# A change to a kernel

A Trainium2 kernel in raw Bass. Each change is traced through the code before it is run; then its result is given, and at the end why.

## The inputs

The reference program's inputs, by name, type and shape:

~~~text
x: float32 [4, 512, 128]
ctx_1024: float32 [4, 77, 128]
L0_xattn_Wq: float32 [128, 128]
L0_xattn_bq: float32 [128]
L0_xattn_Wk: float32 [128, 128]
L0_xattn_bk: float32 [128]
L0_xattn_Wv: float32 [128, 128]
L0_xattn_bv: float32 [128]
L0_xattn_Wo: float32 [128, 128]
L0_xattn_bo: float32 [128]
L0_ffn_w_router: float32 [8, 128]
L0_ffn_Wg: float32 [8, 256, 128]
L0_ffn_Wu: float32 [8, 256, 128]
L0_ffn_Wd: float32 [8, 128, 256]
L0_ffn_sg: float32 [256, 128]
L0_ffn_su: float32 [256, 128]
L0_ffn_sd: float32 [128, 256]
L1_attn_W_qkv: float32 [384, 128]
L1_xattn_ln_media_w: float32 [128]
L1_xattn_ln_media_b: float32 [128]
L1_xattn_ln_lat_w: float32 [128]
L1_xattn_ln_lat_b: float32 [128]
L1_xattn_Wq: float32 [128, 1024]
L1_xattn_bq: float32 [1024]
L1_xattn_Wkv: float32 [128, 2048]
L1_xattn_bkv: float32 [2048]
L1_xattn_Wout: float32 [1024, 128]
L1_xattn_bout: float32 [128]
L1_ffn_cn_w1: float32 [128, 128]
L1_ffn_cn_b1: float32 [128]
L1_ffn_cn_w2: float32 [128, 64]
L1_ffn_cn_b2: float32 [64]
L1_ffn_cn_w3: float32 [64, 32]
L1_ffn_cn_b3: float32 [32]
L1_ffn_cn_w4: float32 [32, 1]
L1_ffn_cn_b4: float32 [1]
L1_ffn_gc_w1: float32 [128, 64]
L1_ffn_gc_b1: float32 [64]
L1_ffn_gc_w2: float32 [64, 32]
L1_ffn_gc_b2: float32 [32]
L1_ffn_gc_w3: float32 [32, 1]
L1_ffn_gc_b3: float32 [1]
L1_ffn_adaptive_range: float32 [1]
~~~

## The kernel

This version passes the check below. Parts that the changes do not touch are left out, as marked.

~~~python
from contextlib import ExitStack
import concourse.bass as bass
from concourse import mybir
F32 = mybir.dt.float32
F32R = mybir.dt.float32r
U32 = mybir.dt.uint32
ACT = mybir.ActivationFunctionType
ALU = mybir.AluOpType
AX = mybir.AxisListType
P = 128
B, S, D = 4, 512, 128
NT = S // P
# ... lines 13 to 21 left out
KEYS_PAD = KEYS + 1
KB = (KEYS + P - 1) // P
E, HID = 8, 256
EXPERTS = E + 1
HB = HID // P
CYCLES = 3
# ... lines 28 to 38 left out
LN_KEYS = ([("A", b) for b in range(B)] + [("media", 0)] + [("B", b) for b in range(B)]
           + [("C", 0), ("C", 1), ("D", 0), ("lat", 0), ("C", 2), ("C", 3)] + D_NORMS
           + [("E", b) for b in range(B)] + [("F", b) for b in range(B)])
LN = {key: n for n, key in enumerate(LN_KEYS)}
# ... lines 43 to 84 left out
def coupling_order(c):
    if c == 0:
        return ["in0", "in1", "in2", "last", "mid0", "in3", "gn0", "low0", "mid1", "gn1", "tw0", "tw1", "gn2", "th0", "low1", "tw2", "tw3", "th1"]
# ... lines 88 to 91 left out
def lane_a_tasks():
    t = [("xT", "A", b) for b in range(B)] + [("rb", 0), ("ctxT",)] + [("rb", b) for b in range(1, B)]
    t += [("xT", "B", 0), ("qT0", 0)]
    for tt in range(TILES):
        t += [("pT", tt, g) for g in range(3)]
        for kind, b in between0(tt):
            t += {"cT": [("cT", b)], "x": [("xT", "B", b)], "q": [("qT0", b)], "media": [("mediaT",)], "xC": [("xT", "C", b)]}.get(kind, [])
    t += [("xT", "C", B - 2), ("cT", B - 1), ("xT", "C", B - 1)]
    for b in range(B - 1):
        t += [("xT", "D", b)] + [("qkv", b, i) for i in range(NT)]
        if b == 1:
            t += [("qT", 0)]
    t += [("latT", 0), ("xT", "D", B - 1)] + [("qkv", B - 1, i) for i in range(NT)] + [("qT", 1)]
    t += [("xT", "F", b) for b in range(B - 1)]
    for c in range(CYCLES):
        for step in coupling_order(c):
            kind, n = step[:-1], step[-1]
            if step == "last":
                t += [("xT", "F", B - 1)]
# ... lines 111 to 115 left out
def lane_v_tasks():
# ... lines 117 to 123 left out
    for e_all in range(B * EXPERTS):
        t += [("down", e_all // EXPERTS, e_all % EXPERTS)]
        if e_all == LAST_ROUTER:
            t += [("router", B - 1)]
        if e_all == BIAS_ROW:
            t += [("cb1",)]
        if e_all == KV0_AT:
# ... lines 131 to 137 stand in the diff
STEPS = PAIRS
MAX_UNITS = {0: [0], 1: [1, 2], 2: [3, 4], 3: [5, 6], 4: [7], 5: [8, 9]}
SCALE_STEP, SOFT_EXP_STEP, SOFT_LN_STEP, KV_STEPS = (0, 4), (0, 7), (1, 7), {(1, 8): 2, (2, 8): 3}
OD_STEPS = {(0, 8): (1, 0), (0, 9): (1, 1), (2, 9): (2, 0), (3, 9): (2, 1), (5, 9): (3, 0), (6, 9): (3, 1)}
LAT_STEPS = {1: 1, 4: 2, 7: 3}
NORM_AT = ((0, 6), (0, 8), (0, 9), (1, 6))
NORM_STEPS = {(p + pair, slot): (i, b) for p, b in LAT_STEPS.items() for i, (pair, slot) in enumerate(NORM_AT)}
# ... lines 145 to 175 left out
PROLOGUE = [("Q", 0), ("K", 0), ("Kt", 0), ("input",), ("scale",), ("V", 0, 0), ("max", 0), ("max", 1), ("qkv",), ("V", 0, 2), ("max", 2),
            ("max", 3), ("V", 0, 4), ("max", 4), ("max", 5), ("Q", 1), ("V", 0, 6), ("max", 6), ("max", 7), ("squares",), ("roots",),
            ("V", 0, 8), ("max", 8), ("max", 9), ("c", 0), ("K", 1), ("turn", 1), ("kv", 1), ("Kt", 1)]
NO_PROJ = ("max", "scale", "input", "qkv", "turn", "squares", "roots")
# ... lines 180 to 187 left out
def decoder(nc, x, ctx, wq0, bq0, wk0, bk0, wv0, bv0, wo0, bo0, w_router, w_g, w_u, w_d, s_g, s_u, s_d, w_qkv,
# ... lines 189 to 191 left out
    with es:
        def sb(name, shape, dt=F32):
            return es.enter_context(nc.sbuf_tensor(name, shape, dt))
        def sem(name):
            return es.enter_context(nc.semaphore(name))
# ... lines 197 to 202 left out
        Y = sb("Y", [P, B, NT, D])
# ... lines 204 to 206 left out
        REG = sb("REG", [P, 6400])
# ... lines 208 to 211 left out
        st = sb("st", [P, 2, NT, 6])
        mv = sb("mv", [P, len(LN), NT, 2])
        ve = sb("ve", [P, len(LN), NT])
        rs = sb("rs", [P, len(LN), NT])
        ident = sb("ident", [P, P])
# ... lines 217 to 222 left out
        iota = sb("iota", [P, E])
# ... lines 224 to 229 left out
        wrT = sb("wrT", [P, E])
# ... lines 231 to 248 left out
        lg = sb("lg", [P, B, NT, E])
        top = sb("top", [P, B, NT, E])
        topi = sb("topi", [P, B, NT, E], U32)
        topf = sb("topf", [P, B, NT, 2])
        dl = sb("dl", [P, B, NT])
        etop = sb("etop", [P, B, NT])
        wtop = sb("wtop", [P, B, 2, NT])
        eq = sb("eq", [P, 2, NT, E])
        comb = sb("comb", [P, B, NT, E])
        kse = sb("kse", [P, B])
        gsum = sb("gsum", [P, B])
        gact1, gact2 = sb("gact1", [64, B]), sb("gact2", [32, B])
# ... lines 261 to 266 stand in the diff
        KA = [[sb(f"KA{r}{h}", [P, KEYS_PAD], F32R) for h in range(2)] for r in range(3)]
        QB = [[sb(f"QB{r}{h}", [P, S], F32R) for h in range(2)] for r in range(3)]
        KBt = [[sb(f"KB{r}{h}", [P, KEYS_PAD], F32R) for h in range(2)] for r in range(3)]
        mxm = sb("mxm", [P, 2, 2, NT])
        mxt = sb("mxt", [P, 2, 2, NT])
        cmx = sb("cmx", [P, 2, 2, NT])
        crow = sb("crow", [2 * NT, 2, P])
        rden = sb("rden", [P, 2, NT])
# ... lines 275 to 290 left out
        DG = Y[:].rearrange("p b t d -> p b (t d)")
# ... lines 292 to 302 left out
        C0, C0T = Y, XT
# ... lines 304 to 306 left out
        KD = Y
        VXv = vflat[:, 3 * NW:3 * NW + B * NT * (D + 1)].rearrange("p (b t n) -> p b t n", b=B, t=NT)
        SQ = vflat[:, 3 * NW + B * NT * (D + 1):3 * NW + B * NT * (D + 1) + 2 * NT * D].rearrange("p (a t n) -> p a t n", a=2, t=NT)
        NSQ = 2 * NT * NH
        sums_at = 3 * NW + B * NT * (D + 1) + 2 * NT * D
        SSQ = [vflat[:, sums_at + NSQ * b:sums_at + NSQ * b + NSQ] for b in range(B - 1)] + [BIG[:, 6520:6520 + NSQ]]
        QTD = XT
        LAT, LATT = Y, XT
        PX = BIG[:, 0:2048].rearrange("p (r n) -> p r n", r=4)
        CT = BIG[:, 2048:2048 + 2 * NT * P].rearrange("p (r t n) -> p r t n", r=2, t=NT)
# ... lines 317 to 322 stand in the diff
        TH = REG[:, 0:2048].rearrange("p (b n) -> p b n", b=B)
        CP = REG[:, 2048:4096].rearrange("p (b n) -> p b n", b=B)
        PS = es.enter_context(nc.psum_tensor("PS", [P, 8, 512], F32))
        def bank_a(n):
# ... lines 327 to 332 stand in the diff
        ctx_in, w0_in, moe_in, qkv_in, perc_in, cn_in, wkv_in = (sem(n) for n in ("ctx_in", "w0_in", "moe_in", "qkv_in", "perc_in", "cn_in", "wkv_in"))
        consts = sem("consts")
        a_full, a_free, v_full, v_free = (sem(n) for n in ("a_full", "a_free", "v_full", "v_free"))
        var_ready, rstd_ready, x_ready = sem("var_ready"), sem("rstd_ready"), sem("x_ready")
        dve_seq, act_seq = sem("dve_seq"), sem("act_seq")
        sq_ready, ss_ready, rn_ready, diag_ready = (sem(n) for n in ("sq_ready", "ss_ready", "rn_ready", "diag_ready"))
        dots_ready, sim_ready, exp_ready = sem("dots_ready"), sem("sim_ready"), sem("exp_ready")
        xr_ready = sem("xr_ready")
        wide_hi, wide_lo, lathi_ready, latlo_ready, med_ready = (sem(n) for n in ("wide_hi", "wide_lo", "lathi_ready", "latlo_ready", "med_ready"))
        uphi_ready, uplo_ready, xhi_ready, xlo_ready = (sem(n) for n in ("uphi_ready", "uplo_ready", "xhi_ready", "xlo_ready"))
        vbd_in, bv1_ready, setup_done = (sem(n) for n in ("vbd_in", "bv1_ready", "setup_done"))
        vbd_zero = sem("vbd_zero")
        th_full, th_free, th_ready, tw_full, cb_ready = (sem(n) for n in ("th_full", "th_free", "th_ready", "tw_full", "cb_ready"))
        s0_ready, s0_sub, p0_ready = (sem(n) for n in ("s0_ready", "s0_sub", "p0_ready"))
        dl_ready, etop_ready = sem("dl_ready"), sem("etop_ready")
        g_ready, u_ready, silu_ready, h_ready = (sem(n) for n in ("g_ready", "u_ready", "silu_ready", "h_ready"))
        vx_ones, sqq_ready, ssq_ready, lnorm_ready, pow_ready, qkn_ready, spe_ready, sp_ready, kvb_ready = (
            sem(n) for n in ("vx_ones", "sqq_ready", "ssq_ready", "lnorm_ready", "pow_ready", "qkn_ready", "spe_ready", "sp_ready", "kvb_ready"))
        pj_full, pj_free, hi_ready, twin_ready = (sem(n) for n in ("pj_full", "pj_free", "hi_ready", "twin_ready"))
        mu_full, mu_free, cm_ready = (sem(n) for n in ("mu_full", "mu_free", "cm_ready"))
# ... lines 353 to 358 stand in the diff
                + [(MEDT[:], MEDHI[:], MEDLO[:])]
                + [(wkv1s[:, 512 * n:512 * n + 512], WKVHI[:, 512 * n:512 * n + 512], WKVLO[:, 512 * n:512 * n + 512]) for n in range(4)])
        N_CONST = 19
        N_VBD = 16 * len(value_pieces())
        N_POOL = 23
        N_E_OPERANDS = 20
        def xtile(k, b):
            return XS[k][:, NT * b:NT * b + NT, :]
        @block.sync
        def _(sp):
            for b in range(B):
                sp.dma_start(XS["0"][:, NT * b:NT * b + NT, :], x[b].rearrange("(t p) d -> p t d", p=P)).then_inc(x_in[b], 16)
            sp.dma_start(ctx_sb[:], ctx.rearrange("b k d -> k b d")).then_inc(ctx_in, 16)
            for dst, src in ((wq0s, wq0), (wk0s, wk0), (wv0s, wv0), (wo0s, wo0)):
                sp.dma_start(dst[:], src).then_inc(w0_in, 16)
            for n, src in enumerate((bq0, bk0, bv0)):
                sp.dma_start(b0s[:, n:n + 1], src.rearrange("(p a) -> p a", a=1)).then_inc(w0_in, 16)
            sp.dma_start(bo0s[:], bo0.partition_broadcast(P)).then_inc(w0_in, 16)
            ne = HB * E * P
            for dst, src, shared in ((wgT, w_g, s_g), (wuT, w_u, s_u), (wdT, w_d, s_d)):
                flat = dst.rearrange("p k d -> p (k d)")
                sp.dma_start(flat[:, 0:ne], src).then_inc(moe_in, 16)
                sp.dma_start(flat[:, ne:], shared).then_inc(moe_in, 16)
            sp.dma_start(wqkvT[:].rearrange("p k d -> p (k d)"), w_qkv).then_inc(qkv_in, 16)
            sp.dma_start(wrT[:], w_router).then_inc(qkv_in, 16)
            for n, src in enumerate((med_w, med_b, lat_w, lat_b)):
                sp.dma_start(lnw[:, n:n + 1], src.rearrange("(p a) -> p a", a=1)).then_inc(perc_in, 16)
            sp.dma_start(wq1s[:], wq1).then_inc(perc_in, 16)
            sp.dma_start(wout1s[:], wout1).then_inc(perc_in, 16)
            sp.dma_start(b1s[:, 0, :], bq1).then_inc(perc_in, 16)
            sp.dma_start(b1s[:, 1, :], bkv1[:, 0:NHP]).then_inc(perc_in, 16)
            sp.dma_start(b1s[:, 2, :], bkv1[:, NHP:2 * NHP]).then_inc(perc_in, 16)
            sp.dma_start(bout1s[:], bout1.partition_broadcast(P)).then_inc(perc_in, 16)
            sp.wait_ge(consts, N_CONST)
            sp.dma_start(cn3[64:P, 32:64], cw3).then_inc(cn_in, 16)
            for i in range(B):
                if i:
                    sp.dma_start(w4col[32 * i:32 * i + 32, 0:1], cw4).then_inc(cn_in, 16)
                    sp.dma_start(cnb[32 * i:32 * i + 32, 2:3], cb3_.rearrange("(p a) -> p a", a=1)).then_inc(cn_in, 16)
            sp.dma_start(cnb[64:P, 1:2], cb2_.rearrange("(p a) -> p a", a=1)).then_inc(cn_in, 16)
            for dst, src in ((cn1, cw1), (cn2, cw2), (cn3, cw3), (gn1, gw1), (gn2, gw2)):
                sp.dma_start(dst[0:src.shape[0], 0:src.shape[1]], src).then_inc(cn_in, 16)
            sp.dma_start(w4col[0:32, 0:1], cw4).then_inc(cn_in, 16)
            sp.dma_start(w4col[0:32, 1:2], gw3).then_inc(cn_in, 16)
            for n, src in enumerate((cb1_, cb2_, cb3_)):
                sp.dma_start(cnb[0:src.shape[0], n:n + 1], src.rearrange("(p a) -> p a", a=1)).then_inc(cn_in, 16)
            sp.dma_start(cnb[:, 3:4], cb4_.partition_broadcast(P)).then_inc(cn_in, 16)
            for n, src in enumerate((gb1, gb2)):
                sp.dma_start(gnb[0:src.shape[0], n:n + 1], src.rearrange("(p a) -> p a", a=1)).then_inc(cn_in, 16)
            sp.dma_start(gnb[:, 2:3], gb3.partition_broadcast(P)).then_inc(cn_in, 16)
            sp.dma_start(ar1[:], arange.partition_broadcast(P)).then_inc(cn_in, 16)
            sp.wait_ge(v_free, LV["v0",] + 1)
            sp.wait_ge(vbd_zero, 1)
            for h, c, k0, r0, n in value_pieces():
                at = (DH + 1) * (h - chunk_window(c))
                sp.dma_start(VBD[r0:r0 + n, c, :, at:at + DH + 1], v0x[k0:k0 + n, :, h, :]).then_inc(vbd_in, 16)
            sp.wait_ge(u_ready, B * EXPERTS * HB)
            sp.dma_start(wkv1s, wkv1).then_inc(wkv_in, 16)
            for p in range(PAIRS):
                r = p % 3
                sp.wait_ge(pj_free, PJ["c", p] + 1)
                for h in range(2):
# ... lines 421 to 430 stand in the diff
            pool.memset(ones[:], 1.0).then_inc(consts, 1)
            pool.memset(half_neg[:], -0.5).then_inc(consts, 1)
            pool.memset(cnb[:], 0.0).then_inc(consts, 1)
            pool.memset(lnb[:], 0.5 * 11.090354888959125).then_inc(consts, 1)
            for w in (cn2, cn3, cn4):
                pool.memset(w[:], 0.0).then_inc(consts, 1)
            pool.memset(hmask[:], 1.0).then_inc(consts, 1)
            pool.memset(twist[:], 0.0).then_inc(consts, 1)
            pool.memset(v0x[:], 1.0).then_inc(consts, 1)
            pool.iota(topi[:, 0, 0, :], pattern=[[1, E]], base=0, channel_multiplier=0).then_inc(consts, 1)
            pool.wait_ge(consts, 12)
            pool.affine_select(out=ident[:], in_=ident[:], compare_op=ALU.not_equal, fill=1.0, base=0,
# ... lines 443 to 461 left out
            def rstd(key):
                n = LN[key]
                rows = CK if key[0] == "media" else P
                pool.wait_ge(var_ready, n + 1)
                pool.tensor_tensor(rs[0:rows, n, :], ve[0:rows, n, :], half_neg[0:rows, 0:NT], ALU.pow).then_inc(rstd_ready, 1)
# ... lines 467 to 485 left out
            pool.wait_ge(v_free, LV["cb0",] + 1)
            def residual0(b):
                pool.wait_ge(a_full, LA["xT", "B", b] + 1)
                pool.tensor_tensor(xtile("A", b), xtile("A", b), CB0[:].unsqueeze(1).broadcast_to([P, NT, D]), ALU.add).then_inc(xr_ready, 1)
            for b in range(B - 1):
                residual0(b)
            def split_x(b):
                pool.wait_ge(xhi_ready, b + 1)
                pool.wait_ge(v_full, LV["router", b] + 1)
                pool.tensor_tensor(XLO[:, b, :], XT[:, b, :], XHI[:, b % 2, :].bitcast(F32), ALU.subtract).then_inc(xlo_ready, 1)
            def split_w(e):
                pool.wait_ge(uphi_ready, e + 1)
                blocks = slice(HB * e, HB * e + HB)
                pool.tensor_tensor(UPLO[:, :, blocks, :], up_weights[:, :, blocks, :], UPHI[:, :, blocks, :].bitcast(F32),
                                   ALU.subtract).then_inc(uplo_ready, 1)
            def split_wide(n):
                whole, lead, rest = WIDE[n]
                pool.wait_ge(wide_hi, n + 1)
                pool.tensor_tensor(rest, whole, lead.bitcast(F32), ALU.subtract).then_inc(wide_lo, 1)
            def split_lat(b):
                pool.wait_ge(lathi_ready, b + 1)
                pool.tensor_tensor(LATLO[:, b, :], LATT[:, b, :], LATHI[:, b, :].bitcast(F32), ALU.subtract).then_inc(latlo_ready, 1)
# ... lines 508 to 537 left out
            pool.wait_ge(v_full, LV["down", B - 1, E] + 1)
            settled(pool.memset(VXA[:, 0, :, :, DW:DW + 1], 1.0))
            def twins(key):
                kind, p = key
                r = p % 3
                for h in range(2):
                    own, other = slice(DW * h, DW * h + DW), slice(DW * (1 - h), DW * (1 - h) + DW)
                    pool.wait_ge(hi_ready, 6 * p + {"Q": 0, "K": 2, "Kt": 4}[kind] + h + 1)
                    if kind == "Q":
                        dst, src = QB[r][h][own, :], QA[r][h][own, :]
                    elif kind == "K":
                        dst, src = KA[r][h][other, 0:S], KA[r][h][own, 0:S]
                    else:
                        dst, src = KA[r][h][other, S:KEYS_PAD], KA[r][h][own, S:KEYS_PAD]
                    pool.tensor_copy(dst, src.bitcast(F32)).then_inc(twin_ready, 1)
                    pool.wait_ge(twin_ready, 6 * p + {"Q": 0, "K": 2, "Kt": 4}[kind] + h + 1)
            def residual1(b):
                pool.wait_ge(x_ready, LN["lat", b] + 1)
                pool.tensor_tensor(xtile("D", b), xtile("D", b), CB1[:].unsqueeze(1).broadcast_to([P, NT, D]), ALU.add).then_inc(xr_ready, 1)
                pool.wait_ge(xr_ready, B + b + 1)
            def rstd_alone(key):
                rstd(key)
                pool.wait_ge(rstd_ready, LN[key] + 1)
# ... lines 561 to 563 left out
            pool.wait_ge(v_free, LV["cb1",] + 1)
            residual1(0)
            for p in range(STEPS):
                for slot in range(SLOTS):
# ... lines 568 to 578 left out
                        elif slot == 8:
                            residual1(LAT_STEPS[p - 1])
                        elif slot == 9:
                            split_lat(LAT_STEPS[p - 1])
                            pool.wait_ge(latlo_ready, LAT_STEPS[p - 1] + 1)
                    if p % NHP == 1 and p > 1 and slot == 7:
                        rstd_alone(("E", p // NHP - 1))
# ... lines 586 to 592 stand in the diff
                n = LA[key]
                act.wait_ge(a_full, n + 1)
                src = bank_a(n)[0:rows, 0:cols]
                if shape:
                    src = src.rearrange(shape[0], **shape[1])
                act.activation(dst, src, func, **kw).then_inc(a_free, 1)
            act.wait_ge(consts, N_CONST)
# ... lines 600 to 605 left out
            for b in range(B):
                evac(("xT", "A", b), XT[:, b, :])
# ... lines 608 to 615 left out
            def input0(b):
                evac(("xT", "B", b), XT[:, b, :])
            def queries0(b):
                evac(("qT0", b), QT0[:, b, :], func=ACT.Identity, bias=b0s[:, 0:1])
            def exp0(tt):
                act.wait_ge(s0_sub, tt + 1)
                act.activation(SM[:, tt % 2, :], SM[:, tt % 2, :], ACT.Exp, scale=SCALE_N).then_inc(p0_ready, 1)
# ... lines 623 to 626 left out
            def split_x(b):
                act.wait_ge(a_free, LA["xT", "C", b] + 1)
# ... lines 629 to 638 left out
            for tt in range(TILES):
                if tt >= 2:
                    act.wait_ge(v_full, LV["pv0", tt - 2] + 1)
# ... lines 642 to 646 left out
                act.activation(PT0[0:chunk_rows(9), tt % 2, 9, :], bank_a(n)[0:chunk_rows(9), P:2 * P], ACT.Copy).then_inc(a_free, 1)
# ... lines 648 to 651 left out
                for kind, b in between0(tt):
# ... lines 653 to 658 left out
                    elif kind == "media":
# ... lines 660 to 662 left out
                        act.wait_ge(a_free, LA["mediaT",] + 1)
# ... lines 664 to 672 left out
            def qkv(b):
                for t in range(NT):
# ... lines 675 to 678 left out
                    act.activation(VXv[:, b, t, 0:D], bank_a(n)[:, 2 * D:3 * D], ACT.Copy).then_inc(a_free, 1)
                act.wait_ge(a_free, LA["qkv", b, NT - 1] + 1)
# ... lines 681 to 690 left out
            def soft_ln(b):
                act.wait_ge(spe_ready, 2 * b + 2)
                act.activation(QD[:, b], QD[:, b], ACT.Ln, bias=ones[:, 0:1])
                act.activation(KD[:, b], KD[:, b], ACT.Ln, bias=ones[:, 0:1]).then_inc(sp_ready, 1)
            def latents(b):
                evac(("latT", b), LATT[:, b, :], func=ACT.Identity, scale=lnw[:, 2:3], bias=lnw[:, 3:4])
                act.wait_ge(a_free, LA["latT", b] + 1)
                act.activation(LATHI[:, b, :], LATT[:, b, :], ACT.Copy).then_inc(lathi_ready, 1)
            for n in range(B * EXPERTS * HB):
# ... lines 700 to 702 left out
                act.activation(SG[:, n % 4, :], PS[:, n % 2, :], ACT.Silu).then_inc(silu_ready, 1)
# ... lines 704 to 721 left out
                if n == HB * EXPERTS + 2:
                    act.wait_ge(v_full, LV["cb1",] + 1)
# ... lines 724 to 731 left out
            def root_ln(b):
                act.wait_ge(ssq_ready, b + 1)
                act.activation(SSQ[b], SSQ[b], ACT.Ln, scale=LN_SCALE).then_inc(act_seq, 1)
            def root_exp(b):
                act.wait_ge(act_seq, b - 1)
                act.activation(SSQ[b], SSQ[b], ACT.Exp, scale=-0.5, bias=lnb[:]).then_inc(lnorm_ready, 1)
# ... lines 738 to 740 left out
            last = B - 1
            act.wait_ge(v_full, LV["down", B - 1, E] + 1)
# ... lines 743 to 745 left out
            def hi(key, h):
# ... lines 747 to 753 left out
                if kind == "Q":
                    dst, width, bias = QA[r][h][own, :], S, b1s[own, 0, hp:hp + 1]
                elif kind == "K":
                    dst, width, bias = KA[r][h][own, 0:S], S, b1s[own, 1, hp:hp + 1]
                else:
                    dst, width, bias = KA[r][h][own, S:KEYS_PAD], KEYS_PAD - S, b1s[own, 1, hp:hp + 1]
                act.activation(dst, PS[own, 6 + n % 2, 0:width], ACT.Identity, bias=bias).then_inc(hi_ready, 1)
# ... lines 761 to 779 left out
            for p in range(STEPS):
                tasks = step_tasks(p)
                for slot in range(SLOTS):
# ... lines 783 to 788 left out
                    act.activation(PX[0:rows, g % 4, :], PS[0:rows, g % 2, :], ACT.Exp, scale=SCALE_W).then_inc(pw_ready, 1)
# ... lines 790 to 798 left out
            for b in range(B - 1):
                evac(("xT", "F", b), FS[:, b, :])
# ... lines 801 to 803 left out
            def narrow(c, pair):
                rows = slice(64 * pair, 64 * pair + 64)
                n = LA["low", c, pair]
                act.wait_ge(a_full, n + 1)
                act.activation(H3[rows, :], bank_a(n)[rows, :], ACT.Gelu, bias=cnb[rows, 2:3]).then_inc(a_free, 1)
            def factors(c, b):
                n = B * c + b
                act.wait_ge(th_full, n + 1)
                if c:
                    act.wait_ge(state_ready, n - B + 1)
                act.activation(TH[:, b, :], PS[:, b % 2, :], ACT.Tanh, scale=0.5, bias=cbias[:, 0:1]).then_inc(th_free, 1)
                act.wait_ge(cb_ready, 1)
                act.wait_ge(th_free, n + 1)
                act.activation(TH[:, b, :], TH[:, b, :], ACT.Identity, scale=cA[:, 0:1], bias=cB[:, b:b + 1]).then_inc(th_ready, 1)
            for c, step in [(c, step) for c in range(CYCLES) for step in coupling_order(c)]:
                kind, i = step[:-1], step[-1]
                if step == "last":
                    evac(("xT", "F", B - 1), FS[:, B - 1, :])
                elif kind == "in":
                    evac(("in", c, int(i)), H1[:, int(i), :], func=ACT.Gelu, bias=cnb[:, 0:1])
                elif kind == "mid":
                    evac(("mid", c, int(i)), H2[:, int(i), :], func=ACT.Gelu, bias=cnb[:, 1:2])
                elif kind == "low":
                    narrow(c, int(i))
                elif kind == "gn":
                    if int(i) == 2:
                        act.wait_ge(coef_ready, 1)
                    gdst, rows, func, scale, bias = global_layers[int(i)]
                    evac(("gn", int(i)), gdst, rows=rows, cols=B, func=func, scale=scale, bias=bias)
# ... lines 833 to 838 stand in the diff
            def link(ins):
                count[0] += 1
                ins.then_inc(dve_seq, 1)
                dve.wait_ge(dve_seq, count[0])
            def norm_stats(key, src, rows=P):
                n = LN[key]
                for t in range(NT):
                    ins = dve.bn_stats(out=st[0:rows, n % 2, t, :], in_=src[0:rows, t, :])
                link(ins)
                for t in range(NT):
                    ins = dve.bn_aggr(out=mv[0:rows, n, t, :], in_=st[0:rows, n % 2, t, :])
                link(ins)
                dve.tensor_scalar_add(ve[0:rows, n, :], mv[0:rows, n, :, 1], LN_EPS).then_inc(var_ready, 1)
            def norm_apply(key, src, dst, rows=P):
                n = LN[key]
                dve.wait_ge(rstd_ready, n + 1)
                for t in range(NT):
                    ins = dve.tensor_scalar(dst[0:rows, t, :], src[0:rows, t, :], mv[0:rows, n, t, 0:1], rs[0:rows, n, t:t + 1],
                                            ALU.subtract, ALU.mult)
                ins.then_inc(x_ready, 1)
            dve.wait_ge(consts, N_CONST)
            dve.tensor_copy(iota[:], topi[:, 0, 0, :])
            dve.tensor_reduce(hm4[:], hmask[:].rearrange("p (g i) -> p i g", g=HG), AX.X, ALU.add)
# ... lines 862 to 866 left out
            for b in range(B):
                dve.wait_ge(rn_ready, b + 1)
                dve.tensor_tensor(DG[:, b, :].rearrange("p (t n) -> p t n", t=NT), ident[:].unsqueeze(1).broadcast_to([P, NT, P]),
                                  rn[:, NT * b:NT * b + NT].unsqueeze(2).broadcast_to([P, NT, P]), ALU.mult).then_inc(diag_ready, 1)
            def sims(b):
                for j in range(NT):
                    n = NT * b + j
                    dve.wait_ge(a_free, LA["rb", b] + 1)
                    link(dve.tensor_scalar(GX[:, n % 2, :], RBv[:, b, :], rn[:, n:n + 1], 1.0 / COS_EPS, ALU.mult, ALU.min))
                    dve.wait_ge(dots_ready, n + 1)
                    dve.wait_ge(sq_ready, TILES)
                    if b >= 2:
                        dve.wait_ge(v_full, LV["oA", b - 2] + 1)
                    dve.tensor_tensor(EX[:, b % 2, j, :], PS[:, j, :], GX[:, n % 2, :], ALU.mult).then_inc(sim_ready, 1)
            def out_a(b):
                n = LV["oA", b]
# ... lines 883 to 885 left out
                dve.wait_ge(v_full, n + 1)
                for t in range(NT):
                    ins = dve.scalar_tensor_tensor(Y[:, b, t, :], bank_v(n)[:, P * t:P * t + P], rinv[:, NT * b + t:NT * b + t + 1],
                                                   XS["0"][:, NT * b + t, :], ALU.mult, ALU.add)
                ins.then_inc(v_free, 1)
                dve.wait_ge(v_free, n + 1)
                link(dve.tensor_tensor(Y[:, b], Y[:, b], xtile("0", b), ALU.add))
                norm_stats(("A", b), Y[:, b])
            def context0():
                n = LV["k0",]
                dve.wait_ge(v_full, n + 1)
                dve.wait_ge(w0_in, N_W0)
                for b in range(B):
                    ins = dve.scalar_tensor_tensor(KBD[:, b], bank_v(n)[:, CK * b:CK * b + CK].unsqueeze(1).broadcast_to([P, HPG, CK]), b0s[:, 1:2],
                                                   hm4[:].unsqueeze(2).broadcast_to([P, HPG, CK]), ALU.add, ALU.mult)
                ins.then_inc(v_free, 1)
                n = LV["v0",]
                dve.wait_ge(v_full, n + 1)
                dve.tensor_copy(v0x[:, :, :, 0:DH], bank_v(n)[0:CK, :].rearrange("p (b h d) -> p b h d", b=B, h=NH)).then_inc(v_free, 1)
                n = LV["cb0",]
                dve.wait_ge(v_full, n + 1)
                dve.tensor_tensor(CB0[:], bank_v(n)[:, 0:D], bo0s[:], ALU.add).then_inc(v_free, 1)
# ... lines 908 to 916 left out
            def max_sub(tt):
# ... lines 918 to 922 left out
                if tt >= 2:
                    dve.wait_ge(a_full, LA["pT", tt - 2, 2] + 1)
                dve.tensor_tensor(SM[:, r, :].rearrange("p (a h k) -> p a h k", a=HG, h=HPG), scores,
                                  top0.unsqueeze(3).broadcast_to([P, HG, HPG, CK]), ALU.subtract).then_inc(s0_sub, 1)
            def y_b(b):
                n = LV["yB", b]
                dve.wait_ge(v_full, n + 1)
                dve.wait_ge(xr_ready, b + 1)
                dve.tensor_tensor(Y[:, b], bank_v(n).rearrange("p (t d) -> p t d", t=NT), xtile("A", b), ALU.add).then_inc(v_free, 1)
                dve.wait_ge(v_free, n + 1)
                norm_stats(("B", b), Y[:, b])
            def divide0(tt):
                b, t = divmod(tt, NT)
                n = LV["pv0", tt]
                dve.wait_ge(v_full, n + 1)
                o = bank_v(n)[:, 0:NH * (DH + 1)].rearrange("p (h d) -> p h d", h=NH)
                link(dve.reciprocal(r0[:, tt % 2, :], o[:, :, DH]))
                dve.tensor_tensor(C0[:, b, t, :].rearrange("p (h d) -> p h d", h=NH), o[:, :, 0:DH],
                                  r0[:, tt % 2, :].unsqueeze(2).broadcast_to([P, NH, DH]), ALU.mult).then_inc(v_free, 1)
            def route(b):
                n = LV["router", b]
                dve.wait_ge(v_full, n + 1)
                dve.tensor_copy(lg[:, b].rearrange("p t e -> p (t e)"), bank_v(n)[:, 0:NT * E]).then_inc(v_free, 1)
                dve.wait_ge(v_free, n + 1)
# ... lines 947 to 949 left out
                dve.tensor_tensor(dl[:, b, :], top[:, b, :, 1], top[:, b, :, 0], ALU.subtract).then_inc(dl_ready, 1)
# ... lines 951 to 979 left out
                    norm_apply(("B", tt // NT - 1), Y[:, tt // NT - 1], xtile("B", tt // NT - 1))
# ... lines 981 to 989 left out
            def gate(n):
# ... lines 991 to 993 left out
                if e_all >= 3:
                    dve.wait_ge(v_full, LV["down", (e_all - 3) // EXPERTS, (e_all - 3) % EXPERTS] + 1)
                dve.tensor_tensor(HX[:, e_all % 3, k, :], PS[:, 2 + n % 2, :], SG[:, n % 4, :], ALU.mult).then_inc(h_ready, 1)
# ... lines 997 to 1009 left out
            def accumulate(e_all):
                b, e = divmod(e_all, EXPERTS)
                n = LV["down", b, e]
                dve.wait_ge(v_full, n + 1)
                if e == E:
                    dve.tensor_tensor(Y[:, b], bank_v(n).rearrange("p (t d) -> p t d", t=NT), Y[:, b], ALU.add).then_inc(v_free, 1)
                else:
# ... lines 1017 to 1019 left out
                    ins.then_inc(v_free, 1)
                dve.wait_ge(v_free, n + 1)
# ... lines 1022 to 1056 left out
            def gather_lane(b):
                n = LV["kv", b]
                dve.wait_ge(v_full, n + 1)
# ... lines 1060 to 1064 left out
            for e_all in range(B * EXPERTS):
# ... lines 1066 to 1073 left out
                if e_all in OD0_AT:
                    h = OD0_AT[e_all]
                    n = LV["oD", 0, h]
                    dve.wait_ge(v_full, n + 1)
                    quotient_d(0, h, bank_v(n)).then_inc(v_free, 1)
                    dve.wait_ge(v_free, n + 1)
# ... lines 1080 to 1086 left out
                    norm_apply(("B", B - 1), Y[:, B - 1], xtile("B", B - 1))
# ... lines 1088 to 1093 left out
                if e_all == BIAS_ROW:
                    n = LV["cb1",]
                    dve.wait_ge(v_full, n + 1)
                    dve.tensor_tensor(CB1[:], bank_v(n)[:, 0:D], bout1s[:], ALU.add).then_inc(v_free, 1)
            def lo(key, h):
# ... lines 1099 to 1103 left out
                if kind == "Q":
                    lead, dst, width, bias = QA[r][h][rows, :], QA[r][h][other, :], S, b1s[rows, 0, hp:hp + 1]
                elif kind == "K":
                    lead, dst, width, bias = KA[r][h][rows, 0:S], KBt[r][h][rows, 0:S], S, b1s[rows, 1, hp:hp + 1]
                else:
                    width = KEYS_PAD - S
                    lead, dst, bias = KA[r][h][rows, S:KEYS_PAD], KBt[r][h][rows, S:KEYS_PAD], b1s[rows, 1, hp:hp + 1]
# ... lines 1111 to 1113 left out
            def value(key):
# ... lines 1115 to 1121 left out
                dve.tensor_copy(VXA[0:rows, b % 2, j, 8 * half:8 * half + 8, 0:DW],
                                PS[0:rows, 6 + n % 2, :].rearrange("p (h d) -> p h d", h=8)).then_inc(pj_free, 1)
            def c_rows(key):
# ... lines 1125 to 1129 left out
                dve.tensor_scalar_mul(crow[:, p % 2, :], PS[0:2 * NT, 6 + n % 2, 0:P], -1.0).then_inc(pj_free, 1)
            def task(key):
# ... lines 1132 to 1137 left out
                elif kind == "qT":
                    dve.wait_ge(pj_full, n + 1)
                    dve.tensor_copy(QTD[:, key[1], :], PS[:, 6 + n % 2, :]).then_inc(pj_free, 1)
# ... lines 1141 to 1143 left out
                elif kind == "oD":
                    _, b, h = key
                    dve.wait_ge(pj_full, n + 1)
                    quotient_d(b, h, PS[:, 6 + n % 2, :]).then_inc(pj_free, 1)
                    dve.wait_ge(pj_free, n + 1)
                elif kind == "latT":
                    dve.wait_ge(pj_full, n + 1)
                    dve.tensor_scalar(LATT[:, key[1], :], PS[:, 6 + n % 2, :], lnw[:, 2:3], lnw[:, 3:4], ALU.mult, ALU.add).then_inc(pj_free, 1)
                elif kind == "oT":
                    dve.wait_ge(pj_full, n + 1)
                    dve.tensor_copy(OT[:, key[1] % NHP, :], PS[:, 6 + n % 2, :]).then_inc(pj_free, 1)
                else:
# ... lines 1156 to 1158 left out
                    dve.tensor_tensor(Y[:, b], PS[:, 6 + n % 2, :].rearrange("p (t d) -> p t d", t=NT), xtile("D", b), ALU.add).then_inc(pj_free, 1)
            def maxima(p, u):
# ... lines 1161 to 1163 left out
                if m < NT:
                    dve.tensor_reduce(mxm[:, p % 2, h, m:m + 1], PS[:, 2 + g % 2, :], AX.X, ALU.max).then_inc(mu_free, 1)
# ... lines 1166 to 1170 left out
            def head_out(head):
# ... lines 1172 to 1178 left out
                dve.tensor_tensor(CT[:, p % 2, :, DW * h:DW * h + DW], o[:, :, 0:DW],
                                  rden[:, head % 2, :].unsqueeze(2).broadcast_to([P, NT, DW]), ALU.mult).then_inc(on_ready, 1)
            for key in PROLOGUE:
# ... lines 1182 to 1188 left out
                elif key[0] == "scale":
# ... lines 1190 to 1192 left out
            for p in range(STEPS):
                tasks = step_tasks(p)
                for slot in range(SLOTS):
# ... lines 1196 to 1208 left out
                    if p % NHP == 1 and p > 1:
                        b = p // NHP - 1
                        if slot == 7:
                            dve.wait_ge(pj_free, PJ["yE", b] + 1)
                            norm_stats(("E", b), Y[:, b])
                        elif slot == 8:
                            norm_apply(("E", b), Y[:, b], xtile("E", b))
# ... lines 1216 to 1225 left out
            dve.wait_ge(pj_free, PJ["yE", B - 1] + 1)
            norm_stats(("E", B - 1), Y[:, B - 1])
            norm_apply(("E", B - 1), Y[:, B - 1], xtile("E", B - 1))
            for b in range(B):
                dve.wait_ge(a_free, LA["xT", "F", b] + 1)
                dve.tensor_reduce(gsum[:, b:b + 1], FS[:, b, :], AX.X, ALU.add).then_inc(gs_ready, 1)
            dve.wait_ge(a_free, LA["gn", 2] + 1)
# ... lines 1233 to 1257 stand in the diff
                n = LA[key]
                if n >= 2:
                    pe.wait_ge(a_free, n - 1)
                emit(bank_a(n)).then_inc(a_full, 1)
            def lane_v(key, emit):
                n = LV[key]
                if n >= 2:
                    pe.wait_ge(v_free, n - 1)
                emit(bank_v(n)).then_inc(v_full, 1)
# ... lines 1267 to 1272 left out
            def transposes(srcs, rows=P):
                def emit(bank):
                    for n, src in enumerate(srcs):
                        ins = pe.transpose(bank[0:src.shape[1], rows * n:rows * n + rows], src, ident[0:rows, 0:rows])
                    return ins
                return emit
# ... lines 1279 to 1281 left out
            for b in range(B):
                pe.wait_ge(x_in[b], 16)
                lane_a(("xT", "A", b), transposes(tiles_of(xtile("0", b))))
            def dots(b):
                pe.wait_ge(diag_ready, b + 1)
                lane_a(("rb", b), lambda bank: mm(bank, ones[:], DG[:, b, :]))
                pe.wait_ge(a_free, LA["xT", "A", b] + 1)
                for j in range(NT):
                    if b:
                        pe.wait_ge(sim_ready, NT * (b - 1) + j + 1)
                    mm(PS[:, j, :], XT[:, b, P * j:P * j + P], XT[:, b, :]).then_inc(dots_ready, 1)
            def out_a(b):
# ... lines 1294 to 1300 left out
                lane_v(("oA", b), emit)
            def context0():
                pe.wait_ge(ctx_in, 16)
                lane_a(("ctxT",), transposes([ctx_sb[:, b, :] for b in range(B)], rows=CK))
                pe.wait_ge(a_free, LA["ctxT",] + 1)
# ... lines 1306 to 1320 left out
            def input0(b):
                pe.wait_ge(x_ready, LN["A", b] + 1)
                lane_a(("xT", "B", b), transposes(tiles_of(xtile("A", b))))
            def queries0(b):
                pe.wait_ge(a_free, LA["xT", "B", b] + 1)
                lane_a(("qT0", b), lambda bank: mm(bank, wq0s[:], XT[:, b, :]))
            def input_c(b):
                pe.wait_ge(x_ready, LN["B", b] + 1)
                lane_a(("xT", "C", b), transposes(tiles_of(xtile("B", b))))
            def route(b):
                pe.wait_ge(a_free, LA["xT", "C", b] + 1)
# ... lines 1332 to 1337 left out
            def scores0(tt):
                b, t = divmod(tt, NT)
                pe.wait_ge(a_free, LA["qT0", b] + 1)
                if tt:
                    pe.wait_ge(s0_sub, tt)
                else:
                    pe.wait_ge(v_free, LV["k0",] + 1)
# ... lines 1345 to 1352 left out
            def weigh0(tt):
                b = tt // NT
                pe.wait_ge(a_free, LA["pT", tt, 2] + 1)
# ... lines 1356 to 1364 left out
            def c_t(b):
                pe.wait_ge(v_free, LV["pv0", NT * b + NT - 1] + 1)
                lane_a(("cT", b), transposes([C0[:, b, t, :] for t in range(NT)]))
            def y_b(b):
                pe.wait_ge(a_free, LA["cT", b] + 1)
# ... lines 1370 to 1377 left out
            for tt in range(TILES):
# ... lines 1379 to 1383 left out
                for kind, b in between0(tt):
# ... lines 1385 to 1392 left out
                    elif kind == "media":
                        pe.wait_ge(x_ready, LN["media", 0] + 1)
# ... lines 1395 to 1403 left out
            def up(e_all):
# ... lines 1405 to 1410 left out
                for k in range(HB):
# ... lines 1412 to 1414 left out
                    product(PS[:, n % 2, :], UPHI[:, 0, HB * e + k, :], UPLO[:, 0, HB * e + k, :], *parts).then_inc(g_ready, 1)
                    if n >= 2:
                        pe.wait_ge(h_ready, n - 1)
                    product(PS[:, 2 + n % 2, :], UPHI[:, 1, HB * e + k, :], UPLO[:, 1, HB * e + k, :], *parts).then_inc(u_ready, 1)
# ... lines 1419 to 1438 left out
                lane_a(("xT", "D", b), transposes(tiles_of(xtile("C", b))))
# ... lines 1440 to 1451 left out
            def latents(b):
                pe.wait_ge(x_ready, LN["lat", b] + 1)
# ... lines 1454 to 1463 left out
            for e_all in range(B * EXPERTS):
# ... lines 1465 to 1479 left out
                if e_all in OD0_AT:
                    pe.wait_ge(a_free, LA["qT", 0] + 1)
# ... lines 1482 to 1485 left out
            pe.wait_ge(v_free, LV["down", B - 1, E] + 1)
            pe.wait_ge(silu_ready, B * EXPERTS * HB)
            pe.wait_ge(wide_lo, 3)
            def s_wide(p, slot):
# ... lines 1490 to 1492 left out
                if g == 0:
                    pe.wait_ge(setup_done, N_E_OPERANDS)
                    pe.wait_ge(a_free, LA["qT", 1] + 1)
# ... lines 1496 to 1519 left out
            def max_unit(p, u):
# ... lines 1521 to 1527 left out
                if m < NT:
                    mm(PS[:, 2 + g % 2, :], QA[r][h][:, P * m:P * m + P], KA[r][h][:, 0:S]).then_inc(mu_full, 1)
# ... lines 1530 to 1534 left out
            def task(key):
# ... lines 1536 to 1567 left out
                elif kind == "oD":
                    _, b, h = key
                    if b == 1:
                        pe.wait_ge(a_free, LA["qT", b] + 1)
# ... lines 1572 to 1575 left out
                elif kind == "latT":
                    b = key[1]
                    pe.wait_ge(x_ready, LN["lat", b] + 1)
                    for t in range(NT):
                        ins = pe.transpose(bank[:, P * t:P * t + P], LAT[:, b, t, :], ident[:])
                elif kind == "c":
                    p = key[1]
                    pe.wait_ge(cm_ready, 2 * (p + 1))
                    ins = pe.transpose(bank[0:2 * NT, 0:P], cmx[:, p % 2].rearrange("p h t -> p (h t)"), ident[:])
                elif kind == "oT":
                    p = key[1]
                    pe.wait_ge(on_ready, 2 * (p + 1))
                    for t in range(NT):
                        ins = pe.transpose(bank[:, P * t:P * t + P], CT[:, p % 2, t, :], ident[:])
# ... lines 1590 to 1596 left out
            for key in PROLOGUE:
# ... lines 1598 to 1605 left out
                elif key[0] in ("scale", "squares", "roots"):
# ... lines 1607 to 1622 left out
            def input_f(b):
                pe.wait_ge(x_ready, LN["E", b] + 1)
                lane_a(("xT", "F", b), transposes(tiles_of(xtile("E", b))))
            pe.wait_ge(on_ready, 2 * PAIRS)
            for b in range(B - 1):
                input_f(b)
            task(EPILOGUE[1])
            pe.wait_ge(cn_in, N_CN)
            pe.wait_ge(setup_done, N_POOL)
# ... lines 1632 to 1638 stand in the diff
                else:
                    pe.wait_ge(a_free, LA["xT", "F", b] + 1)
                lane_a(("in", c, b), lambda bank: mm(bank, cn1[:], FS[:, b, :]))
            def second_layer(c, pair):
                pe.wait_ge(a_free, LA["in", c, 2 * pair + 1] + 1)
                def emit(bank):
                    mm(bank[0:64, :], cn2[:, 0:64], H1[:, 2 * pair, :])
                    return mm(bank[64:P, :], cn2[:, 0:64], H1[:, 2 * pair + 1, :])
                lane_a(("mid", c, pair), emit)
            def third_layer(c, pair):
                pe.wait_ge(a_free, LA["mid", c, pair] + 1)
                rows = slice(64 * pair, 64 * pair + 64)
                lane_a(("low", c, pair), lambda bank: mm(bank[rows, :], cn3[:, 0:64], H2[:, pair, :]))
            def last_layer(c, pair):
                pe.wait_ge(a_free, LA["low", c, pair] + 1)
                if c or pair:
                    pe.wait_ge(th_free, B * c + 2 * pair)
                for b in (2 * pair, 2 * pair + 1):
                    rows = slice(32 * b, 32 * b + 32)
                    mm(PS[:, b % 2, :], cn4[rows, :], H3[rows, :]).then_inc(th_full, 1)
            for c, step in [(c, step) for c in range(CYCLES) for step in coupling_order(c)]:
                kind, i = step[:-1], step[-1]
                if step == "last":
# ... lines 1662 to 1670 left out
                elif kind == "tw":
                    if c == 0:
                        pe.wait_ge(pj_free, len(PJ))
                    mm(bank_w(int(i)), twist[:], FS[:, int(i), :]).then_inc(tw_full, 1)
                else:
# ... lines 1676 to 1678 left out
                    else:
                        pe.wait_ge(a_free, LA["gn", int(i) - 1] + 1)
                    lane_a(("gn", int(i)), lambda bank: mm(bank[0:rows, 0:B], gw[:], gsrc[:]))
            for b in range(B - 2):
                back(b)
            for b in range(B - 2, B):
                back(b)
# ... lines 1686 to 1718 left out
~~~

## The check

Each version is built for the chip and then run in the instruction-level simulator with its race detector on. The run must end, and the outputs must be finite and agree with the reference within bounds. A version can fail by a data race, a semaphore race, a deadlock, NaN or inf, wrong values, a read of memory that it has not written, or a refusal by the build. The simulator fills memory that was never written with NaN and refuses most reads of bytes that still belong to an earlier tile.

## Change 1, to the kernel above

~~~diff
--- before.py
+++ after.py
@@ -131,7 +131,6 @@
             t += [("kv", 0)]
         if e_all in OD0_AT:
             t += [("oD", 0, OD0_AT[e_all])]
-    t += [("back", b) for b in range(B)]
     return {key: n for n, key in enumerate(t)}
 LA, LV = lane_a_tasks(), lane_v_tasks()
 SLOTS = 2 * KB
@@ -261,6 +260,8 @@
         gth = sb("gth", [P, B])
         cA, cB = sb("cA", [P, 1]), sb("cB", [P, B])
         cbias = sb("cbias", [P, 2])
+        nmean = sb("nmean", [P, B, NT])
+        shift = sb("shift", [P, B, NT])
         KVB = sb("KVB", [P, B, D + NH])
         qa_at = (nc.sbuf_base + 31) // 32 * 32
         QA = [[sb(f"QA{r}{h}", [P, S], F32R) for h in range(2)] for r in range(3)]
@@ -317,6 +318,7 @@
         OT = REG[:, 0:NHP * S].rearrange("p (c n) -> p c n", c=NHP)
         wkv1s = REG[:, 6400 - 2 * INNER:6400]
         FS = XT
+        XR = Y[:].rearrange("p b t d -> p b (t d)")
         H1 = BIG[:, 0:2048].rearrange("p (b n) -> p b n", b=B)
         H2 = BIG[:, 2048:4096].rearrange("p (b n) -> p b n", b=B)
         H3 = BIG[:, 4096:4608]
@@ -327,6 +329,8 @@
             return PS[:, 4 + n % 2, :]
         def bank_v(n):
             return PS[:, 6 + n % 2, :]
+        def bank_o(b):
+            return PS[:, (6, 7, 4, 5)[b], :].rearrange("p (t d) -> p t d", t=NT)
         def bank_w(b):
             return PS[:, (6, 7, 2, 3)[b], :]
         x_in = [sem(f"x_in{b}") for b in range(B)]
@@ -353,6 +357,8 @@
         c_in = [sem(f"c_in{r}") for r in range(3)]
         sw_ready, pw_ready, pv_ready, on_ready = (sem(n) for n in ("sw_ready", "pw_ready", "pv_ready", "on_ready"))
         gs_ready, coef_ready, state_ready, out_sem = (sem(n) for n in ("gs_ready", "coef_ready", "state_ready", "out_sem"))
+        kept_ready, rest_ready, back_full, nmean_ready, shift_ready, out_act, out_dve = (sem(n) for n in (
+            "kept_ready", "rest_ready", "back_full", "nmean_ready", "shift_ready", "out_act", "out_dve"))
         block = es.enter_context(nc.Block())
         N_W0, N_MOE, N_QKV, N_PERC, N_CN = 16 * 8, 16 * 6, 16 * 2, 16 * 10, 16 * 23
         WIDE = ([(wq1s[:, 512 * n:512 * n + 512], WQHI[:, 512 * n:512 * n + 512], WQLO[:, 512 * n:512 * n + 512]) for n in range(2)]
@@ -421,10 +427,15 @@
                     row = DW * (1 - h)
                     sp.dma_start(QB[r][h][row:row + 1, :].bitcast(F32).rearrange("a (t n) -> a t n", t=NT),
                                  crow[NT * h:NT * h + NT, p % 2, :]).then_inc(c_in[r], 16)
-            for b in range(B):
-                sp.wait_ge(x_ready, LN["F", b] + 1)
+            for b in range(B - 1):
+                sp.wait_ge(out_act, b + 1)
                 sp.dma_start(out[b].rearrange("(t p) d -> p t d", p=P), XS["0"][:, NT * b:NT * b + NT, :]).then_inc(out_sem, 16)
-            sp.wait_ge(out_sem, 16 * B)
+            last = out[B - 1].rearrange("(t p) d -> p t d", p=P)
+            sp.wait_ge(out_dve, 1)
+            sp.dma_start(last[:, 0:2, :], xtile("0", B - 1)[:, 0:2, :]).then_inc(out_sem, 16)
+            sp.wait_ge(out_act, B)
+            sp.dma_start(last[:, 2:NT, :], xtile("0", B - 1)[:, 2:NT, :]).then_inc(out_sem, 16)
+            sp.wait_ge(out_sem, 16 * (B + 1))
         @block.gpsimd
         def _(pool):
             pool.memset(ident[:], 0.0).then_inc(consts, 1)
@@ -586,7 +597,17 @@
             last_layers()
             rstd(("E", B - 1))
             for b in range(B):
+                pool.wait_ge(a_free, LA["xT", "F", b] + 1)
+                pool.tensor_copy(XR[:, b, :], FS[:, b, :]).then_inc(kept_ready, 1)
+            for b in range(B):
+                pool.wait_ge(state_ready, B * (CYCLES - 2) + b + 1)
+                pool.wait_ge(kept_ready, b + 1)
+                pool.tensor_tensor(XR[:, b, :], XR[:, b, :], FS[:, b, :], ALU.add).then_inc(rest_ready, 1)
+            for b in range(B):
                 rstd(("F", b))
+                pool.wait_ge(rstd_ready, LN["F", b] + 1)
+                pool.wait_ge(nmean_ready, b + 1)
+                pool.tensor_tensor(shift[:, b, :], nmean[:, b, :], rs[:, LN["F", b], :], ALU.mult).then_inc(shift_ready, 1)
         @block.scalar
         def _(act):
             def evac(key, dst, rows=P, cols=512, func=ACT.Copy, shape=None, **kw):
@@ -833,6 +854,12 @@
                 elif kind == "th":
                     for b in (2 * int(i), 2 * int(i) + 1):
                         factors(c, b)
+            for b in range(B):
+                act.wait_ge(shift_ready, b + 1)
+                for t in range(NT if b < B - 1 else 2):
+                    t = t if b < B - 1 else t + 2
+                    ins = act.activation(xtile("0", b)[:, t, :], bank_o(b)[:, t, :], ACT.Identity, scale=rs[:, LN["F", b], t:t + 1], bias=shift[:, b, t:t + 1])
+                ins.then_inc(out_act, 1)
         @block.vector
         def _(dve):
             count = [0]
@@ -1233,25 +1260,31 @@
             link(dve.tensor_scalar(cB[:], gth[:], ar1[:], 0.7, ALU.mult, ALU.mult))
             dve.tensor_scalar_add(cB[:], cB[:], 0.1).then_inc(cb_ready, 1)
             def back(b):
-                n = LV["back", b]
-                dve.wait_ge(v_full, n + 1)
-                dve.tensor_tensor(Y[:, b], bank_v(n).rearrange("p (t d) -> p t d", t=NT), xtile("E", b), ALU.add).then_inc(v_free, 1)
-                dve.wait_ge(v_free, n + 1)
-                norm_stats(("F", b), Y[:, b])
-                if b:
-                    norm_apply(("F", b - 1), Y[:, b - 1], xtile("0", b - 1))
+                n = LN["F", b]
+                dve.wait_ge(back_full, b + 1)
+                norm_stats(("F", b), bank_o(b))
+                dve.tensor_scalar_mul(nmean[:, b, :], mv[:, n, :, 0], -1.0).then_inc(nmean_ready, 1)
             for c in range(CYCLES):
                 for b in range(B):
-                    if c == CYCLES - 1 and b == 2:
-                        back(0)
-                        back(1)
+                    if c == CYCLES - 1 and b >= 2:
+                        back(b - 2)
                     dve.wait_ge(tw_full, B * c + b + 1)
                     dve.wait_ge(th_ready, B * c + b + 1)
                     link(dve.tensor_tensor(CP[:, b, :], TH[:, b, :], bank_w(b), ALU.mult))
-                    dve.tensor_tensor(FS[:, b, :], FS[:, b, :], CP[:, b, :], ALU.add).then_inc(state_ready, 1)
+                    if c == 0:
+                        dve.wait_ge(kept_ready, b + 1)
+                    if c == CYCLES - 1:
+                        dve.wait_ge(rest_ready, b + 1)
+                        dve.tensor_tensor(FS[:, b, :], XR[:, b, :], CP[:, b, :], ALU.add).then_inc(state_ready, 1)
+                    else:
+                        dve.tensor_tensor(FS[:, b, :], FS[:, b, :], CP[:, b, :], ALU.add).then_inc(state_ready, 1)
             for b in range(B - 2, B):
                 back(b)
-            norm_apply(("F", B - 1), Y[:, B - 1], xtile("0", B - 1))
+            n = LN["F", B - 1]
+            dve.wait_ge(rstd_ready, n + 1)
+            for t in range(2):
+                ins = dve.tensor_scalar(xtile("0", B - 1)[:, t, :], bank_o(B - 1)[:, t, :], mv[:, n, t, 0:1], rs[:, n, t:t + 1], ALU.subtract, ALU.mult)
+            ins.then_inc(out_dve, 1)
         @block.tensor
         def _(pe):
             def lane_a(key, emit):
@@ -1632,7 +1665,8 @@
             global_layers = ((gn1, gsum, 64), (gn2, gact1, 32), (gn3, gact2, P))
             def back(b):
                 pe.wait_ge(state_ready, B * (CYCLES - 1) + max(b, 1) + 1)
-                lane_v(("back", b), transposes([FS[:, b, P * t:P * t + P] for t in range(NT)]))
+                bank = bank_o(b).rearrange("p t d -> p (t d)")
+                transposes([FS[:, b, P * t:P * t + P] for t in range(NT)])(bank).then_inc(back_full, 1)
             def first_layer(c, b):
                 if c:
                     pe.wait_ge(state_ready, B * (c - 1) + b + 1)
~~~

### Trace

1. Hunks in order.
 - `lane_v_tasks`: the four `("back", b)` entries leave LV.
 - New SBUF: `nmean` and `shift`, each [128, 4, 4] fp32.
 - `XR`: a flat view of Y.
 - `bank_o(b)`: PSUM banks 6, 7, 4, 5.
 - Seven new semaphores.
 - SP output: three whole DMAs behind `out_act`, and two half DMAs for b=3 behind `out_dve` and `out_act`.
 - Pool tail: copy FS to XR, add FS to XR, then `rstd` and `shift`.
 - ACT tail: normalised output from `bank_o` into `xtile("0", b)`.
 - DVE: `back` takes statistics from PSUM; the last cycle adds XR; the final two blocks of b=3 are applied here.
 - PE: `back` writes `bank_o(b)` and increments `back_full`.

2. Arithmetic of the residual. Formerly the result was the transpose of final FS plus `xtile("E", b)`. Now XR = FS0 (a copy of the transposed E input). With CYCLES = 3, the second Pool loop waits for `state_ready` 4 + b + 1, so it adds FS after c=1. At c=2, FS = XR + CP = FS0 + FS(c=1) + CP. That is the final state plus the input, so the transpose carries both terms. The sum is the same up to rounding.

3. Can DVE change FS before Pool copies it? For c=0, `dve.wait_ge(kept_ready, b + 1)` stands before the FS add. At c=1 no wait is needed, since the copy is already finished. At c=2, `rest_ready` b + 1 precedes both the overwrite of FS and the read of XR. On Pool, `kept_ready` b + 1 precedes the second access to XR, and `state_ready` 5..8 precedes the reads of FS. Both directions are ordered.

4. XR is Y. Who still reads Y? `norm_stats(("E", b), Y[:, b])` and `norm_apply` of E do. Pool waits for `a_free` of `("xT", "F", b)`; that evacuation needs the PE transpose, which waits for `x_ready` of E b, incremented by the last block of `norm_apply`. So Y[:, b] is finished with. The former residual read of `xtile("E", b)` is gone, and new `back` never touches Y. No stale reader remains in the printed lines.

5. Is there a cycle of waits? DVE at c=2, b=0 needs `state_ready` 5 to reach Pool, then `rest_ready` 1; state 5 came from c=1. PE `back(0)` and `back(1)` wait for 8 + 1 + 1 = 10, met after DVE's b=1. DVE calls `back(0)` before b=2 and needs only `back_full` 1. PE then waits for 11 for `back(2)`, which DVE gives after `back(0)`. `back(1)` runs before b=3, then state 12 releases `back(3)`.
 PE's earlier cycle-2 work waits in `last_layer` for `th_free` at most 10, for which ACT needs `state_ready` 6. Pool enters `rstd(("F", 0))` after its rest loop, which needs state 8 at most. The graph advances without a loop.

6. Banks 6 and 7. `bank_w(0)` and `bank_w(1)` share them with `bank_o(0)` and `bank_o(1)`. DVE reads them in the linked multiply before states 9 and 10, and PE waits for 10. The removed `v_free` waits are replaced by this one.

7. Banks 4 and 5 are the lane A banks. Does an ACT evacuation overlap `back(2)`? In `last_layer(c, 1)` PE waits for `a_free` of `("low", c, 1)`, and ACT's evacuations are in order. State 11 requires `th_ready` 11, the factor computed from that low layer. The order for c=2 is left out, but both low layers must precede their factors by those waits. All earlier readers of banks 4 and 5 are finished.

8. Statistics. `norm_stats` links the bn_stats group and the bn_aggr group, so `mv` is ready for the epsilon add and for `nmean`. `bn_stats` reads one PSUM input, which VectorE may do. `st` is indexed n % 2 and its previous reader was linked. `ve` reaches Pool through `var_ready` n + 1; F keys are consecutive and in order.

9. The shift. Pool waits for its own `rstd_ready` n + 1 before reading `rs`, and `nmean_ready` b + 1 before `nmean`. ACT waits for `shift_ready` b + 1, later than both, so scale and bias are written. Identity gives rs·x − mean·rs, the correct normalisation. All Pool operands are SBUF. The `mv` values of DVE's final apply were written before its link.

10. Output. For b < 3 ACT handles t = 0..3 and increments after the last; `out_act` b + 1 guards the DMA. For b=3 `t + 2` gives 2 and 3, while DVE writes 0 and 1. The two DMAs take 0:2 and 2:4. `out_sem` sums 16·5 = 80, and `16 * (B + 1)` is 80. Destinations are disjoint.

11. Do two engines meet in one bank at the tail? For b=0, 1, 2 ACT reads `bank_o(b)` only after DVE's statistics, by `nmean_ready` and then `shift_ready`, and DVE does not return. DVE meanwhile works on other banks.
 For b=3 `bank_o(3)` is bank 5. After Pool raises `rstd_ready` n + 1, DVE starts
 `dve.tensor_scalar(xtile("0", B - 1)[:, t, :], bank_o(B - 1)[:, t, :], ...)` for t = 0, 1. Pool then raises `shift_ready` 4, and ACT starts `act.activation(..., bank_o(b)[:, t, :], ...)` for t = 2, 3.
 DVE waits only for `rstd_ready`, ACT only for `shift_ready`. Neither waits for the other's increment; `out_dve` and `out_act` go only to SP.

12. Do disjoint columns close that question? Columns 0:256 and 256:512 lie in one 2 KiB bank, over all 128 partitions. "PSUM — Partial Sum Buffer" in the Trainium skill counts ScalarE and VectorE reads of one bank and quadrant at once as a collision, disjoint columns included, with wrong data for the readers. The small Pool multiply between the two releases delays ACT slightly, but orders nothing; ACT may also be released late by its own b=2 work. Overlap is open in both directions. Elsewhere in the printed tail, engine changes on a bank pass through a semaphore.

13. Does a comparable pair exist in the printed passing code? `hi` on ACT and `lo` on DVE read the same projection bank, but the waits of `lo` are left out. It takes `lead`, which `hi` writes, so the data imply hi before lo. The gate and up products use separate banks. Nothing printed shows an unordered ACT and DVE read of one bank being accepted.

14. Remaining places. Growth is 128 bytes per partition, too small for a sum. Seven semaphores join under a hundred in the printed lines, against the 256 on the core, of which some are reserved. No printed wait uses the dropped `LV["back", b]` or `x_ready` of F.

15. Weighing. The residual rewrite, FS handover, bank reuse and output counts close. The one fault found is the unordered pair of reads in bank 5 for batch 3. It touches no common bytes, so a detector that compares only bytes, or reads against writes, would let it through; one that applies the bank rule would report it. The forecast is a PSUM bank conflict between DVE and ACT at the final apply, held with moderate confidence.

Verdict before the run: it fails with a data race (chance of passing: 45 in 100).

### Result

The version failed with a data race.

~~~text
PsumBankConflict: PSUM bank conflict (core 0): Activation READ(PS) and the earlier DVE READ(PS) both use PSUM bank 5, partitions 0-31, and nothing orders them: the earlier instruction is DVE instruction #1696 and engine Activation is only synchronized with DVE instructions through #1694.
Prior Instruction I-6609 : DVE TensorScalarPtr out=[dt.float32@X_EVEN_set+1664:[[2048, 128], [1, 128]]] in=[dt.float32@PS_set+2688:[[4096, 128], [1, 128]], dt.float32@mv_set+226:[[232, 128], [1, 1]], dt.float32@rs_set+113:[[116, 128], [1, 1]]] op0=AluOpType.subtract reverse0=False op1=AluOpType.mult reverse1=False apply_transpose=False is_tensor_scalar_addr=False is_scalar_tensor_tensor=False is_tensor_tensor_scan=False negate_second_output=False  update:S[out_dve]++1
Current Instruction I-3277 : ACT Activation wait:S[shift_ready]>=4 out=[dt.float32@X_EVEN_set+1792:[[2048, 128], [1, 128]]] in=[dt.float32@PS_set+2816:[[4096, 128], [1, 128]], dt.float32@shift_set+14:[[16, 128], [1, 1]], dt.float32@rs_set+114:[[116, 128], [1, 1]], 0] func=ActivationFunctionType.Identity 
~~~

## Trying a fix

Steps 11 and 12 found this: I-6609 is DVE's batch 3 `tensor_scalar`, I-3277 ACT's half behind `shift_ready` 4, both reading bank 5. ACT is ordered only through DVE #1694, not #1696. A repair can order the two reads; ACT waiting on the existing `out_dve` does.

~~~diff
--- before.py
+++ after.py
@@ -857,4 +857,6 @@
             for b in range(B):
                 act.wait_ge(shift_ready, b + 1)
+                if b == B - 1:
+                    act.wait_ge(out_dve, 1)
                 for t in range(NT if b < B - 1 else 2):
                     t = t if b < B - 1 else t + 2
~~~

`out_dve` rises on DVE's last read of bank 5, and DVE completes in order, so ACT's two reads follow both. No cycle arises: DVE's final apply needs `rstd_ready` from Pool and nothing from ACT's output loop. SP still sees `out_dve` at 1, and no count changes. For batches 0 to 2 the statistics already precede ACT. The remaining risk is a value error or an output DMA fault that the early stop hid, which looks small. Chance of passing: 93 in 100.

The patched version passed the check.

The run confirms the cause: one wait on `out_dve` removes the conflict, and no other fault shows; the patched version was not run on a chip. The patch cures the fault, since ACT's two reads of bank 5 now follow DVE's two. It gives up the overlap of the two halves of batch 3, while the split of the work stays. Putting the halves in different banks would be another mend.

## Why change 1 failed

The rule that decides the case, in the message and in the Trainium skill's page "PSUM — Partial Sum Buffer", goes by bank and partitions, not bytes.

Before the change, `back` on DVE read its transposes from `bank_v`, that is banks 6 and 7, and `norm_apply` took `Y` from SBUF, so ACT did not read the banks of `back` in the tail. The change puts batch 3 in bank 5 and has both engines read it there.

On a chip, the page measured such overlapping ScalarE and VectorE reads as `PSUM_COLLISION` with mostly wrong data, so a run whose reads overlap would be harmed. This kernel on a chip: not run.

The trace in hindsight. The forecast before the first run was right. Steps 11 and 12 decided it and hold. Step 1 is false where it says "the final two blocks of b=3 are applied here": DVE's `for t in range(2)` takes blocks 0 and 1, the first two; step 10 has it right. The result settles step 15's doubt whether the detector applies the bank rule to two reads. Step 13 rested on the left-out waits of `lo`, and step 7 on the left-out order for c=2, though it argued from printed waits. The trace named no second fault, and the patched version showed none.

To carry over. When a change splits one PSUM bank's evacuation between ScalarE and VectorE, check that a semaphore orders the two engines' reads or that their parts lie in different banks or quadrants; disjoint columns are not enough.
